# Re-ordering start-up and per-tile work across the Activation, Vector and Tensor queues of the gated cross-attention and routed FFN kernel

A Trainium2 kernel in raw Bass, reviewed for correctness before it was run.

## The reference

~~~python
import numpy as np
import jax
import jax.numpy as jnp
def _softmax(x, axis=-1):
    return jax.nn.softmax(x, axis=axis)
def _gelu(x):
    return jax.nn.gelu(x, approximate=True)
def _silu(x):
    return jax.nn.silu(x)
def _sigmoid(x):
    return jax.nn.sigmoid(x)
def _layernorm(x, axis=-1, eps=1e-05):
    m = jnp.mean(x, axis=axis, keepdims=True)
    v = jnp.var(x, axis=axis, keepdims=True)
    return (x - m) / jnp.sqrt(v + eps)
def _scatter_add(tgt, idx, src, axis=0):
    return tgt.at[idx].add(src)
def _segment_sum(src, seg, n):
    return jax.ops.segment_sum(src, seg, n)
kernel_name = 'mk_flamingo_gated_d1_seqx_r4_076500'
def setup_inputs(seed: int=0):
    np.random.seed(seed)
    _w = jnp.asarray
    def _rec_inputs():
        import jax
        import jax.numpy as jnp
        _rk = jax.random.key(seed)
        x = -7.109e-05 + 0.9999 * jax.random.normal(jax.random.fold_in(_rk, 1), (4, 512, 1024), jnp.float32)
        _lenS = 512 - jax.random.randint(jax.random.fold_in(_rk, 7), (4,), 0, max(1, 512 // 4) + 1, jnp.int32)
        _lenS2 = 64 - jax.random.randint(jax.random.fold_in(_rk, 8), (4,), 0, max(1, 64 // 4) + 1, jnp.int32)
        _ctx_4096P = jax.random.normal(jax.random.fold_in(_rk, 11), (4, 16, 1024), jnp.float32)
        _ctx_4096c = jax.random.dirichlet(jax.random.fold_in(_rk, 511), 0.3 * jnp.ones((16,), jnp.float32), (4, 64))
        _ctx_4096t = jnp.einsum('bsk,bkd->bsd', _ctx_4096c, _ctx_4096P)
        _ctx_4096t = _ctx_4096t * jax.lax.rsqrt(jnp.mean(jnp.square(_ctx_4096t)) + 1e-12) * 0.953939
        ctx_4096 = -2.6191e-05 + 0.999952 * (_ctx_4096t + 0.3 * jax.random.normal(jax.random.fold_in(_rk, 611), (4, 64, 1024), jnp.float32))
        _g = jax.random.normal(jax.random.fold_in(_rk, 9001), (2, 1), jnp.float32)
        _g = jnp.sign(_g) * jnp.maximum(jnp.abs(_g), 1.0) + (_g == 0) * 1.0
        g_xattn = _g[0]
        g_ffn = _g[1]
        return (x, ctx_4096, g_xattn, g_ffn)
    x, ctx_4096, g_xattn, g_ffn = _rec_inputs()
    def _L0_xattn_setup():
        import jax, jax.numpy as jnp
        import numpy as np
        TEXT_DIM = 1024
        FEATURE_DIM = 1024
        def _xavier_uniform(key, shape):
            fan_in, fan_out = (shape[1], shape[0])
            limit = float(np.sqrt(6.0 / (fan_in + fan_out)))
            return jax.random.uniform(key, shape, jnp.float32, -limit, limit)
        key = jax.random.key(seed)
        k1, k2, k3, k4 = jax.random.split(key, 4)
        text = jax.random.normal(k1, (8, 512, TEXT_DIM), jnp.float32)
        features = jax.random.normal(k2, (8, 144, FEATURE_DIM), jnp.float32)
        Wq = _xavier_uniform(k3, (FEATURE_DIM, TEXT_DIM))
        bq = jnp.zeros((FEATURE_DIM,), jnp.float32)
        Wk = _xavier_uniform(k4, (FEATURE_DIM, FEATURE_DIM))
        bk = jnp.zeros((FEATURE_DIM,), jnp.float32)
        return {'text': text, 'features': features, 'Wq': Wq, 'bq': bq, 'Wk': Wk, 'bk': bk}
    _L0_xattn_all = _L0_xattn_setup()
    _L0_xattn_in = {k: v for k, v in _L0_xattn_all.items() if k in ('Wq', 'bq', 'Wk', 'bk')}
    del _L0_xattn_all
    def _L0_ffn_setup():
        import jax, jax.numpy as jnp
        import numpy as np
        @jax.custom_vjp
        def ste_sign(w):
            return jnp.sign(w)
        def _ste_fwd(w):
            return (jnp.sign(w), w)
        def _ste_bwd(w, g):
            mask = ((w > -1) & (w < 1)).astype(g.dtype)
            return (g * mask,)
        ste_sign.defvjp(_ste_fwd, _ste_bwd)
        key = jax.random.key(seed)
        k = jax.random.split(key, 6)
        B, S, H, O, E = (4, 512, 1024, 1024, 8)
        return {'x': jax.random.normal(k[0], (B, S, H), dtype=jnp.float32), 'weight': jax.random.normal(k[1], (O, H), dtype=jnp.float32) * 0.02, 'bias': jax.random.normal(k[2], (O,), dtype=jnp.float32) * 0.02, 'gate_w': jax.random.normal(k[3], (E, H), dtype=jnp.float32) * 0.02, 'in_channel_scale': jax.random.normal(k[4], (E, H), dtype=jnp.float32), 'out_channel_scale': jax.random.normal(k[5], (E, O), dtype=jnp.float32)}
    _L0_ffn_all = _L0_ffn_setup()
    _L0_ffn_in = {k: v for k, v in _L0_ffn_all.items() if k in ('weight', 'bias', 'gate_w', 'in_channel_scale', 'out_channel_scale')}
    del _L0_ffn_all
    return {'x': x, 'ctx_4096': ctx_4096, 'g_xattn': g_xattn, 'g_ffn': g_ffn, 'L0_xattn_Wq': _L0_xattn_in['Wq'], 'L0_xattn_bq': _L0_xattn_in['bq'], 'L0_xattn_Wk': _L0_xattn_in['Wk'], 'L0_xattn_bk': _L0_xattn_in['bk'], 'L0_ffn_weight': _L0_ffn_in['weight'], 'L0_ffn_bias': _L0_ffn_in['bias'], 'L0_ffn_gate_w': _L0_ffn_in['gate_w'], 'L0_ffn_in_channel_scale': _L0_ffn_in['in_channel_scale'], 'L0_ffn_out_channel_scale': _L0_ffn_in['out_channel_scale']}
def reference(x, ctx_4096, g_xattn, g_ffn, L0_xattn_Wq, L0_xattn_bq, L0_xattn_Wk, L0_xattn_bk, L0_ffn_weight, L0_ffn_bias, L0_ffn_gate_w, L0_ffn_in_channel_scale, L0_ffn_out_channel_scale):
    import jax
    import jax.numpy as jnp
    def _L0_xattn_ref(text, features, Wq, bq, Wk, bk):
        import jax, jax.numpy as jnp
        import numpy as np
        TEXT_DIM = 1024
        FEATURE_DIM = 1024
        def _xavier_uniform(key, shape):
            fan_in, fan_out = (shape[1], shape[0])
            limit = float(np.sqrt(6.0 / (fan_in + fan_out)))
            return jax.random.uniform(key, shape, jnp.float32, -limit, limit)
        Q = jnp.einsum('btx,dx->btd', text, Wq) + bq
        K = jnp.einsum('bpx,dx->bpd', features, Wk) + bk
        scale = 1.0 / jnp.sqrt(jnp.asarray(K.shape[-1], K.dtype))
        scores = jnp.einsum('btd,bpd->btp', Q, K) * scale
        attn = jax.nn.softmax(scores, axis=-1)
        attended = jnp.einsum('btp,bpd->btd', attn, features)
        return attended
    def _L0_ffn_ref(x, weight, bias, gate_w, in_channel_scale, out_channel_scale):
        import jax, jax.numpy as jnp
        import numpy as np
        @jax.custom_vjp
        def ste_sign(w):
            return jnp.sign(w)
        def _ste_fwd(w):
            return (jnp.sign(w), w)
        def _ste_bwd(w, g):
            mask = ((w > -1) & (w < 1)).astype(g.dtype)
            return (g * mask,)
        ste_sign.defvjp(_ste_fwd, _ste_bwd)
        B, S, H = x.shape
        xf = x.reshape(-1, H)
        router_logits = xf @ gate_w.T
        routing = jax.nn.softmax(router_logits.astype(jnp.float32), axis=1).astype(x.dtype)
        in_scale = routing @ in_channel_scale
        out_scale = routing @ out_channel_scale
        wb = ste_sign(weight)
        out = xf * in_scale @ wb.T * out_scale + bias
        return out.reshape(B, S, -1)
    x = x + jnp.tanh(g_xattn[0]) * _L0_xattn_ref(_layernorm(x, axis=-1), ctx_4096, L0_xattn_Wq, L0_xattn_bq, L0_xattn_Wk, L0_xattn_bk)
    x = x + jnp.tanh(g_ffn[0]) * _L0_ffn_ref(_layernorm(x, axis=-1), L0_ffn_weight, L0_ffn_bias, L0_ffn_gate_w, L0_ffn_in_channel_scale, L0_ffn_out_channel_scale)
    return x
_drawn_inputs = setup_inputs
def setup_inputs(seed=0):
    import zlib
    import numpy as np
    out = dict(_drawn_inputs(seed))
    spreads = {'L0_xattn_bq': (0.0, 0.353), 'L0_xattn_bk': (0.0, 0.8)}
    factors = {'L0_ffn_bias': 8.0}
    for name, (base, spread) in spreads.items():
        noise = np.random.default_rng([zlib.crc32(name.encode()), seed]).standard_normal(out[name].shape)
        drawn = base * np.exp(spread * noise) if base else spread * noise
        out[name] = jnp.asarray(drawn.astype(out[name].dtype))
    for name, factor in factors.items():
        out[name] = (out[name] * factor).astype(out[name].dtype)
    return out
~~~

## The kernel before

This version passed the check below.

~~~python
import concourse.bass as bass
from concourse import mybir
from contextlib import ExitStack
class Steps:
    def __init__(self, eng, sem):
        self.eng, self.sem, self.count, self.loop = eng, sem, 0, 0
    def done(self, instruction):
        instruction.then_inc(self.sem, 1)
        self.count += 1
    def wait(self):
        self.eng.wait_ge(self.sem, self.loop + self.count)
def gated_cross_attention_and_routed_ffn(nc, x_rows, x_cols, ctx_rows, ctx_cols, g_xattn, g_ffn, wq_rows, bq_cols,
                                         wk_cols, bk_cols, w_cols, ffn_bias, gate_w, in_scale, out_scale, y_rows):
    f32, f32r = mybir.dt.float32, mybir.dt.float32r
    ALU, ACT, AX = mybir.AluOpType, mybir.ActivationFunctionType, mybir.AxisListType
    P = 128
    T, D = x_rows.shape
    NB, NC = ctx_rows.shape[0], ctx_rows.shape[1]
    E = gate_w.shape[0]
    CH = D // P
    NT = T // P
    TPB = NT // NB
    H = D // 2
    CW = D + E
    AW = CW // 3
    KW = P
    EPS = 1e-5
    SC = float(D) ** -0.5
    CTX = NB * NC
    LATER = (3, 4, 5, 6, 3, 5, 6, 5)
    GRP = 32
    ctx = ExitStack()
    with ctx:
        def sb(name, shape, dt=f32):
            return ctx.enter_context(nc.sbuf_tensor(name, shape, dt))
        def sem(name):
            return ctx.enter_context(nc.semaphore(name))
        wk_sb = sb("wk_sb", [P, CH * D])
        wq_sb = sb("wq_sb", [P, CH * D])
        ctxT = sb("ctxT", [P, CH, CTX])
        kT = sb("kT", [P, CH, CTX])
        kqg = sb("kqg", [P, NB * CH * KW])
        signT = sb("signT", [P, CH, D], f32r)
        w_stage = sb("w_stage", [P, 2, D])
        ctxs = sb("ctxs", [P, NB * CW], f32r)
        scales = sb("scales", [P, 2, D], f32r)
        x_sb = sb("x_sb", [P, 2, D])
        xT_sb = sb("xT_sb", [P, 2, CH, P])
        x1 = sb("x1", [P, 2, D])
        aT_hi = sb("aT_hi", [P, 2, CH, P], f32r)
        aT_lo = sb("aT_lo", [P, 2, CH, P], f32r)
        ident = sb("ident", [P, P])
        ones = sb("ones", [P, P])
        cbias = sb("cbias", [P, CTX])
        cacc = sb("cacc", [P, CTX])
        cgs = sb("cgs", [P, CTX // P, E])
        wq_mean = sb("wq_mean", [P, CH])
        nmean0 = sb("nmean0", [P, 1])
        ssq0 = sb("ssq0", [P, 1])
        eps_d = sb("eps_d", [P, 1])
        bqT = sb("bqT", [P, CH])
        bkT = sb("bkT", [P, CH])
        gates = sb("gates", [P, 2])
        tgates = sb("tgates", [P, 2])
        att_hi = sb("att_hi", [P, P], f32r)
        att_lo = sb("att_lo", [P, P], f32r)
        s_sb = sb("s_sb", [P, NC])
        e_sb = sb("e_sb", [P, NC])
        e2 = sb("e2", [P, 2, NC])
        route = sb("route", [P, 4, GRP])
        routeT = sb("routeT", [P, P], f32r)
        xgate = sb("xgate", [P, 2, E])
        logit = sb("logit", [P, E])
        eroute = sb("eroute", [P, E])
        hold = sb("hold", [P, 1])
        neg_half = sb("neg_half", [P, 1])
        st = sb("st", [P, 2, 6])
        mv0 = sb("mv0", [P, 2])
        mv1 = sb("mv1", [P, 2, 2])
        veps0 = sb("veps0", [P, 1])
        veps1 = sb("veps1", [P, 1])
        rstd0 = sb("rstd0", [P, 1])
        rstd1 = sb("rstd1", [P, 2])
        rfin = sb("rfin", [P, 2])
        nmax = sb("nmax", [P, 1])
        esum = sb("esum", [P, 1])
        erec = sb("erec", [P, 1])
        rmax = sb("rmax", [P, 1])
        rbias = sb("rbias", [P, 1])
        rsum = sb("rsum", [P, 1])
        rrec = sb("rrec", [P, 1])
        bank = [ctx.enter_context(nc.psum_tensor(f"bank{i}", [P, H], f32)) for i in range(8)]
        wk3 = wk_sb[:, :].rearrange("p (c d) -> p c d", c=CH)
        wq3 = wq_sb[:, :].rearrange("p (c d) -> p c d", c=CH)
        ctx_raw = wk_sb[:, 0:NB * CW].rearrange("p (b d) -> p b d", b=NB)
        scale_raw = wk_sb[:, NB * CW:NB * CW + 2 * D].rearrange("p (s d) -> p s d", s=2)
        bias_bc = wk_sb[:, NB * CW + 2 * D:NB * CW + 3 * D]
        junk = wk_sb[:, NB * CW + 3 * D:NB * CW + 3 * D + D // 2].bitcast(mybir.dt.bfloat16)
        x1b = wk_sb[:, 0:2 * D].rearrange("p (s d) -> p s d", s=2)
        a_sb = wk_sb[:, 2 * D:3 * D]
        os_sb = scale_raw
        y_sb = wq_sb[:, 0:2 * D].rearrange("p (s d) -> p s d", s=2)
        gw = x1[0:E, 1, :]
        w_raw = [buf[:, c, :] for buf in (w_stage, x1, w_stage, w_stage) for c in range(2)]
        kqg4 = kqg[:, :].rearrange("p (b c w) -> p b c w", b=NB, c=CH)
        gwT = kqg4[:, NB - 1, :, :]
        ctxs3 = ctxs[:, :].rearrange("p (b d) -> p b d", b=NB)
        gw_loaded = sem("gw_loaded")
        small_loaded = sem("small_loaded")
        ctxT_loaded = [sem(f"ctxT_loaded{c}") for c in range(CH)]
        wq_means = sem("wq_means")
        gwT_zero = sem("gwT_zero")
        kqb_made = sem("kqb_made")
        kqb_ready = sem("kqb_ready")
        ssq0_ready = sem("ssq0_ready")
        gates_copied = sem("gates_copied")
        wk_loaded = [sem(f"wk_loaded{c}") for c in range(CH)]
        wq_loaded = [sem(f"wq_loaded{c}") for c in range(CH)]
        ctx_loaded = [sem(f"ctx_loaded{i}") for i in range(2)]
        scale_loaded = sem("scale_loaded")
        bias_loaded = sem("bias_loaded")
        w_loaded = [sem(f"w_loaded{c}") for c in range(CH)]
        x_loaded = [sem(f"x_loaded{s}") for s in range(2)]
        xT_loaded = [sem(f"xT_loaded{s}") for s in range(2)]
        y_free = [sem(f"y_free{s}") for s in range(2)]
        consts = sem("consts")
        scale_zero = sem("scale_zero")
        gw_ready = sem("gw_ready")
        gwT_made = sem("gwT_made")
        gwT_ready = sem("gwT_ready")
        tanh_ready = sem("tanh_ready")
        k_made = sem("k_made")
        kT_act = sem("kT_act")
        kT_dve = sem("kT_dve")
        wq_centred = sem("wq_centred")
        kq_made = sem("kq_made")
        kq_act = sem("kq_act")
        kq_dve = sem("kq_dve")
        cacc_ready = sem("cacc_ready")
        cbias_made = sem("cbias_made")
        cbias_ready = sem("cbias_ready")
        cg_made = sem("cg_made")
        cg_ready = sem("cg_ready")
        ctx_hi = sem("ctx_hi")
        ctx_lo = sem("ctx_lo")
        scale_hi = sem("scale_hi")
        scale_lo = sem("scale_lo")
        sign_ready = sem("sign_ready")
        gb_ready = sem("gb_ready")
        act_steps = sem("act_steps")
        dve_steps = sem("dve_steps")
        pool_steps = sem("pool_steps")
        scores_made = sem("scores_made")
        rstd0_ready = sem("rstd0_ready")
        nmax_ready = sem("nmax_ready")
        exp_ready = sem("exp_ready")
        e2_ready = sem("e2_ready")
        attT_made = sem("attT_made")
        att_hi_ready = sem("att_hi_ready")
        att_lo_ready = sem("att_lo_ready")
        attended_made = sem("attended_made")
        x1_ready = sem("x1_ready")
        x1b_ready = sem("x1b_ready")
        veps1_ready = sem("veps1_ready")
        rstd1_ready = sem("rstd1_ready")
        rbias_ready = sem("rbias_ready")
        rexp_ready = sem("rexp_ready")
        route_ready = sem("route_ready")
        routeT_made = sem("routeT_made")
        route_hi = sem("route_hi")
        route_lo = sem("route_lo")
        is_made = sem("is_made")
        os_made = sem("os_made")
        os_ready = sem("os_ready")
        a_ready = sem("a_ready")
        aT_made = sem("aT_made")
        aT_hi_ready = sem("aT_hi_ready")
        aT_lo_ready = sem("aT_lo_ready")
        ffn_made = sem("ffn_made")
        scaled_ready = sem("scaled_ready")
        y_ready = sem("y_ready")
        block = ctx.enter_context(nc.Block())
        def half(h):
            return slice(h * H, (h + 1) * H)
        def pairs(eng, steps, per_pair, iteration):
            with eng.Fori(0, (NT - 4) // 2) as i:
                if steps is not None:
                    start, steps.loop = steps.count, i * per_pair
                for c in range(2):
                    iteration(2 * i + (2 + c), c, (2 * i + (3 + c)) // TPB)
                if steps is not None:
                    assert steps.count - start == per_pair, steps.count - start
                    steps.loop, steps.count = 0, start + per_pair * ((NT - 4) // 2)
        @block.sync
        def _(sp):
            sp.dma_start(gw, gate_w).then_inc(gw_loaded, 16)
            for c in range(CH):
                sp.dma_start(ctxT[:, c, :], ctx_cols[:, c, :]).then_inc(ctxT_loaded[c], 16)
                sp.dma_start(wk3[:, c, :], wk_cols[c * P:(c + 1) * P, :]).then_inc(wk_loaded[c], 16)
            for c in range(CH):
                sp.dma_start(wq3[:, c, :], wq_rows[c * P:(c + 1) * P, :]).then_inc(wq_loaded[c], 16)
            def load(t, s):
                sp.dma_start(xT_sb[:, s, :, :], x_cols[bass.ds(t * P, P), :, :]).then_inc(xT_loaded[s], 16)
                sp.dma_start(x_sb[:, s, :], x_rows[bass.ds(t * P, P), :]).then_inc(x_loaded[s], 16)
            for t in range(2):
                load(t, t)
            def load_w(c):
                sp.dma_start(w_raw[c], w_cols[c * P:(c + 1) * P, :]).then_inc(w_loaded[c], 16)
            sp.wait_ge(gwT_made, 1)
            for c in range(4):
                load_w(c)
            for c in (4, 5):
                sp.wait_ge(sign_ready, c - 3)
                load_w(c)
            sp.wait_ge(k_made, CH)
            def load_context(b0):
                for d in range(2):
                    sp.dma_start(ctx_raw[d * NC:(d + 1) * NC, b0:b0 + 2, 0:D],
                                 ctx_rows[b0:b0 + 2].rearrange("b p d -> p b d")).then_inc(ctx_loaded[b0 // 2], 16)
            load_context(0)
            sp.wait_ge(scale_zero, 1)
            for g in range(4):
                for n, src in enumerate((in_scale, out_scale)):
                    sp.dma_start(scale_raw[g * GRP:g * GRP + E, n, :], src).then_inc(scale_loaded, 16)
            for c in (6, 7):
                sp.wait_ge(sign_ready, c - 1)
                load_w(c)
            load_context(2)
            sp.dma_start(bias_bc, ffn_bias.rearrange("(a n) -> a n", a=1).to_broadcast([P, D])).then_inc(bias_loaded, 16)
            def load_into_used(t, s):
                sp.wait_ge(scores_made, t - 1)
                sp.wait_ge(x1_ready, t - 1)
                load(t, s)
            def store(t, s):
                for h in range(2):
                    sp.wait_ge(y_ready, 2 * t + (h + 1))
                    sp.dma_start(y_rows[bass.ds(t * P, P), half(h)], y_sb[:, s, half(h)]).then_inc(y_free[s], 16)
            load_into_used(2, 0)
            sp.wait_ge(kqb_made, CH)
            for s in range(2):
                sp.sem_inc(y_free[s], 16)
            load_into_used(3, 1)
            with sp.Fori(0, (NT - 4) // 2) as i:
                for c in range(2):
                    store(2 * i + c, c)
                    load_into_used(2 * i + (4 + c), c)
            for t in range(NT - 4, NT):
                store(t, t % 2)
            for s in range(2):
                sp.wait_ge(y_free[s], 32 * (NT // 2) + 16)
        @block.gpsimd
        def _(pool):
            steps = Steps(pool, pool_steps)
            steps.done(nc.gpsimd.memset(ident[:, :], 0.0))
            nc.gpsimd.memset(kqg4[:, :, :, NC + E:KW], 0.0)
            nc.gpsimd.memset(gwT[:, :, 0:NC], 0.0).then_inc(gwT_zero, 1)
            steps.wait()
            nc.gpsimd.affine_select(out=ident[:, :], in_=ident[:, :], compare_op=ALU.not_equal, fill=1.0, base=0,
                                    pattern=[[-1, P]], channel_multiplier=1).then_inc(consts, 1)
            nc.gpsimd.memset(ones[:, :], 1.0).then_inc(consts, 1)
            nc.gpsimd.memset(eps_d[:, :], EPS * D)
            nc.gpsimd.memset(neg_half[:, :], -0.5)
            nc.gpsimd.memset(route[:, :, :], 0.0).then_inc(consts, 1)
            pool.wait_ge(k_made, CH)
            nc.gpsimd.memset(scale_raw, 0.0).then_inc(scale_zero, 1)
            def x_rstd(t):
                pool.wait_ge(ssq0_ready, t + 1)
                steps.done(nc.gpsimd.tensor_tensor(veps0[:, :], ssq0[:, :], eps_d[:, :], ALU.add))
                steps.wait()
                nc.gpsimd.tensor_tensor(rstd0[:, :], veps0[:, :], neg_half[:, :], ALU.pow).then_inc(rstd0_ready, 1)
            def iteration(j, s, b=None, prev=True, cur=True, nxt=True):
                def add_up(h):
                    if h == 0:
                        pool.wait_ge(x1b_ready, j)
                    pool.wait_ge(scaled_ready, 2 * j + (h - 1))
                    nc.gpsimd.tensor_tensor(y_sb[:, 1 - s, half(h)], y_sb[:, 1 - s, half(h)],
                                            x1b[:, 1 - s, half(h)], ALU.add).then_inc(y_ready, 1)
                if prev:
                    add_up(0)
                    add_up(1)
                if nxt and not (isinstance(j, int) and j + 2 >= NT):
                    x_rstd(j + 2)
                if nxt:
                    pool.wait_ge(veps1_ready, j + 2)
                    nc.gpsimd.tensor_tensor(rstd1[:, 1 - s:2 - s], veps1[:, :], neg_half[:, :], ALU.pow)\
                      .then_inc(rstd1_ready, 1)
                    if prev:
                        pool.wait_ge(y_ready, 2 * j)
                    nc.gpsimd.tensor_tensor(x1b[:, 1 - s, :], x1[:, 1 - s, :], bias_bc, ALU.add).then_inc(x1b_ready, 1)
            pool.wait_ge(consts, 3)
            x_rstd(0)
            pool.wait_ge(rstd0_ready, 1)
            pool.wait_ge(scale_hi, 1)
            for g in (1, 3):
                if g == 3:
                    pool.wait_ge(scale_lo, 1)
                rows = slice(g * GRP, (g + 1) * GRP)
                nc.gpsimd.tensor_tensor(scales[rows, :, :], scale_raw[rows, :, :], scales[rows, :, :].bitcast(f32),
                                        ALU.subtract).then_inc(scale_lo, 1)
            pool.wait_ge(scale_lo, 2)
            pool.wait_ge(gb_ready, 1)
            iteration(-1, 1, prev=False, cur=False)
            iteration(0, 0, prev=False)
            iteration(1, 1)
            pairs(pool, steps, 2, iteration)
            iteration(NT - 2, 0)
            iteration(NT - 1, 1, nxt=False)
            iteration(NT, 0, cur=False, nxt=False)
        @block.scalar
        def _(act):
            act.dma_start(bqT[:, :], bq_cols).then_inc(small_loaded, 16)
            act.dma_start(bkT[:, :], bk_cols).then_inc(small_loaded, 16)
            act.dma_start(gates[:, 0:1], g_xattn.rearrange("(a n) -> a n", a=1).to_broadcast([P, 1])).then_inc(small_loaded, 16)
            act.dma_start(gates[:, 1:2], g_ffn.rearrange("(a n) -> a n", a=1).to_broadcast([P, 1])).then_inc(small_loaded, 16)
            steps = Steps(act, act_steps)
            for c in range(CH):
                act.wait_ge(wq_loaded[c], 16)
                nc.scalar.activation(signT[:, c, :], wq3[:, c, :], ACT.Copy, scale=1.0 / D,
                                     accum_out=wq_mean[:, c:c + 1]).then_inc(wq_means, 1)
            act.wait_ge(small_loaded, 64)
            nc.scalar.activation(tgates[:, :], gates[:, :], ACT.Tanh).then_inc(tanh_ready, 1)
            def x_statistics(t, s, out):
                act.wait_ge(x_loaded[s], 16 * (t // 2) + 16)
                steps.done(nc.scalar.activation(out, x_sb[:, s, :], ACT.Copy, scale=-1.0 / D,
                                                accum_out=nmean0[:, 0:1]))
                steps.wait()
                nc.scalar.activation(out, x_sb[:, s, :], ACT.Square, bias=nmean0[:, 0:1],
                                     accum_out=ssq0[:, 0:1]).then_inc(ssq0_ready, 1)
            for c in range(0, CH, 2):
                act.wait_ge(k_made, c + 1)
                nc.scalar.activation(kT[:, c, :], bank[c][:, 0:CTX], ACT.Identity, bias=bkT[:, c:c + 1]).then_inc(kT_act, 1)
            for m in range(CTX // P):
                act.wait_ge(cg_made, m + 1)
                nc.scalar.activation(cgs[:, m, :], bank[m][:, NC:NC + E], ACT.Copy).then_inc(cg_ready, 1)
            act.wait_ge(wq_means, CH)
            x_statistics(0, 0, signT[:, 0, :])
            def context_high(b):
                act.wait_ge(ctx_loaded[b // 2], 32)
                nc.scalar.activation(ctxs3[:, b, :], ctx_raw[:, b, :], ACT.Copy).then_inc(ctx_hi, 1)
            def signs(chunks):
                for n in chunks:
                    act.wait_ge(w_loaded[n], 16)
                    nc.scalar.activation(signT[:, n, :], w_raw[n], ACT.Sign).then_inc(sign_ready, 1)
            def kq_out(m, first, made, ready):
                act.wait_ge(made, m + 1)
                src = bank[m if first == 0 else LATER[m]][:, 0:2 * NC].rearrange("p (b n) -> p b n", b=2)
                nc.scalar.activation(kqg4[:, first:first + 2, m, 0:NC], src, ACT.Copy).then_inc(ready, 1)
            act.wait_ge(ssq0_ready, 1)
            signs(range(0, 2))
            kq_out(0, 0, kq_made, kq_act)
            signs(range(2, 4))
            kq_out(2, 0, kq_made, kq_act)
            signs(range(4, 6))
            kq_out(4, 0, kq_made, kq_act)
            act.wait_ge(cbias_made, 1)
            nc.scalar.activation(cbias[:, :], bank[7][:, 0:CTX], ACT.Copy, scale=SC).then_inc(cbias_ready, 1)
            act.wait_ge(scale_loaded, 16 * 8)
            nc.scalar.activation(scales[:, :, :], scale_raw, ACT.Copy).then_inc(scale_hi, 1)
            kq_out(6, 0, kq_made, kq_act)
            act.wait_ge(gates_copied, 1)
            context_high(0)
            context_high(1)
            kq_out(0, 2, kqb_made, kqb_ready)
            def iteration(j, s, b=None, prev=True, cur=True, nxt=True, kqb=0):
                if cur:
                    act.wait_ge(routeT_made, j + 1)
                    nc.scalar.activation(routeT[:, :], bank[2][:, 0:P], ACT.Copy).then_inc(route_hi, 1)
                if nxt:
                    act.wait_ge(nmax_ready, j + 2)
                    nc.scalar.activation(e_sb[:, :], s_sb[:, :], ACT.Exp, bias=nmax[:, 0:1],
                                         accum_out=esum[:, 0:1]).then_inc(exp_ready, 1)
                if kqb == 2:
                    kq_out(5, 2, kqb_made, kqb_ready)
                if cur:
                    for h in range(2):
                        act.wait_ge(os_made, 2 * j + (h + 1))
                        nc.scalar.activation(os_sb[:, s, half(h)], bank[h][:, :], ACT.Copy).then_inc(os_ready, 1)
                if kqb == 1:
                    kq_out(1, 2, kqb_made, kqb_ready)
                if nxt:
                    act.wait_ge(attT_made, j + 2)
                    nc.scalar.activation(att_hi[:, :], bank[7][:, 0:P], ACT.Copy).then_inc(att_hi_ready, 1)
                if kqb == 1:
                    kq_out(2, 2, kqb_made, kqb_ready)
                    context_high(2)
                    context_high(3)
                if kqb == 2:
                    kq_out(6, 2, kqb_made, kqb_ready)
                if cur:
                    for h in range(2):
                        act.wait_ge(aT_made, 2 * j + (h + 1))
                        nc.scalar.activation(aT_hi[:, s, h * CH // 2:(h + 1) * CH // 2, :],
                                             bank[3 + h][:, :].rearrange("p (c t) -> p c t", t=P), ACT.Copy)\
                          .then_inc(aT_hi_ready, 1)
                if kqb == 1:
                    for m in range(3, 5):
                        kq_out(m, 2, kqb_made, kqb_ready)
                if kqb == 2:
                    kq_out(7, 2, kqb_made, kqb_ready)
                if nxt and not (isinstance(j, int) and j + 2 >= NT):
                    x_statistics(j + 2, s, junk)
                if nxt:
                    act.wait_ge(rbias_ready, j + 2)
                    nc.scalar.activation(eroute[:, :], logit[:, :], ACT.Exp, bias=rbias[:, 0:1],
                                         scale=rstd1[:, 1 - s:2 - s], accum_out=rsum[:, 0:1]).then_inc(rexp_ready, 1)
            iteration(-1, 1, prev=False, cur=False, kqb=1)
            signs(range(6, CH))
            iteration(0, 0, prev=False, kqb=2)
            iteration(1, 1)
            pairs(act, steps, 2, iteration)
            iteration(NT - 2, 0)
            iteration(NT - 1, 1, nxt=False)
        @block.vector
        def _(dve):
            steps = Steps(dve, dve_steps)
            def mean_var(src, out):
                for h in range(2):
                    last = nc.vector.bn_stats(st[0:src.shape[0], h, :], src[:, half(h)])
                steps.done(last)
                steps.wait()
                nc.vector.memset(hold[:, :], 0.0)
                steps.done(nc.vector.bn_aggr(out, st[0:src.shape[0], :, :]))
                steps.wait()
            dve.wait_ge(gw_loaded, 16)
            mean_var(gw, mv0[0:E, :])
            nc.vector.tensor_scalar(gw, gw, mv0[0:E, 0:1], None, ALU.subtract).then_inc(gw_ready, 1)
            dve.wait_ge(gwT_zero, 1)
            dve.wait_ge(gwT_made, 1)
            turned = bank[7][:, 0:CH * E].rearrange("p (c e) -> p c e", e=E)
            for b in range(NB):
                last = nc.vector.tensor_copy(kqg4[:, b, :, NC:NC + E], turned)
            last.then_inc(gwT_ready, 1)
            for c in range(CH):
                dve.wait_ge(wq_means, c + 1)
                nc.vector.tensor_scalar(wq3[:, c, :], wq3[:, c, :], wq_mean[:, c:c + 1], None, ALU.subtract).then_inc(wq_centred, 1)
            dve.wait_ge(small_loaded, 64)
            for c in range(1, CH, 2):
                dve.wait_ge(k_made, c + 1)
                nc.vector.tensor_scalar(kT[:, c, :], bank[c][:, 0:CTX], bkT[:, c:c + 1], None, ALU.add).then_inc(kT_dve, 1)
            dve.wait_ge(kT_dve, CH // 2)
            dve.wait_ge(kT_act, CH // 2)
            for c in range(CH):
                if c == 0:
                    ins = nc.vector.tensor_scalar(cacc[:, :], kT[:, c, :], bqT[:, c:c + 1], None, ALU.mult)
                else:
                    ins = nc.vector.scalar_tensor_tensor(out=cacc[:, :], in0=kT[:, c, :], scalar=bqT[:, c:c + 1],
                                                         in1=cacc[:, :], op0=ALU.mult, op1=ALU.add)
                if c == CH - 1:
                    ins.then_inc(cacc_ready, 1)
                else:
                    steps.done(ins)
                    steps.wait()
            dve.wait_ge(cg_ready, CTX // P)
            for b in range(NB):
                rows = slice((b % 2) * NC, (b % 2 + 1) * NC)
                for d in range(2):
                    last = nc.vector.tensor_copy(ctx_raw[d * NC:(d + 1) * NC, b, D:CW], cgs[rows, b // 2, :])
            last.then_inc(gates_copied, 1)
            def context_low(b):
                dve.wait_ge(ctx_hi, b + 1)
                nc.vector.tensor_tensor(ctxs3[NC:P, b, :], ctx_raw[NC:P, b, :], ctxs3[NC:P, b, :].bitcast(f32),
                                        ALU.subtract).then_inc(ctx_lo, 1)
            def kq_out(m):
                dve.wait_ge(kq_made, m + 1)
                nc.vector.tensor_copy(kqg4[:, 0:2, m, 0:NC], bank[m][:, 0:2 * NC].rearrange("p (b n) -> p b n", b=2))\
                  .then_inc(kq_dve, 1)
            for m in range(1, CH, 2):
                if m == CH - 1:
                    context_low(0)
                kq_out(m)
            context_low(1)
            def iteration(j, s, b=None, prev=True, cur=True, nxt=True, first=False):
                n = 1 - s
                def scale_output(h):
                    dve.wait_ge(ffn_made, 2 * j + (h - 1))
                    nc.vector.scalar_tensor_tensor(out=y_sb[:, n, half(h)], in0=bank[5 + h][:, :],
                                                   scalar=rfin[:, n:n + 1], in1=os_sb[:, n, half(h)],
                                                   op0=ALU.mult, op1=ALU.mult).then_inc(scaled_ready, 1)
                def low_half(h):
                    dve.wait_ge(aT_hi_ready, 2 * j + (h + 1))
                    chunks = slice(h * CH // 2, (h + 1) * CH // 2)
                    nc.vector.tensor_tensor(aT_lo[:, s, chunks, :], bank[3 + h][:, :].rearrange("p (c t) -> p c t", t=P),
                                            aT_hi[:, s, chunks, :].bitcast(f32), ALU.subtract).then_inc(aT_lo_ready, 1)
                if nxt:
                    dve.wait_ge(scores_made, j + 2)
                    dve.wait_ge(rstd0_ready, j + 2)
                    steps.done(nc.vector.scalar_tensor_tensor(
                        out=s_sb[:, :], in0=bank[7][:, 0:NC], scalar=rstd0[:, 0:1],
                        in1=cbias[:, bass.ds(b * NC, NC)], op0=ALU.mult, op1=ALU.add))
                    nc.vector.tensor_copy(xgate[:, n, :], bank[7][:, NC:NC + E])
                    steps.wait()
                    nc.vector.reduce_max(nmax[:, :], s_sb[:, :], AX.X, negate=True).then_inc(nmax_ready, 1)
                if prev:
                    dve.wait_ge(y_free[n], 32 * ((j - 1) // 2) + 16)
                    scale_output(0)
                if cur:
                    dve.wait_ge(route_hi, j + 1)
                    nc.vector.tensor_tensor(routeT[NC:P, :], bank[2][NC:P, 0:P], routeT[NC:P, :].bitcast(f32),
                                            ALU.subtract).then_inc(route_lo, 1)
                if nxt:
                    dve.wait_ge(exp_ready, j + 2)
                    steps.done(nc.vector.reciprocal(erec[:, :], esum[:, :]))
                    steps.wait()
                    nc.vector.tensor_scalar(e2[:, :, :], e_sb[:, :].unsqueeze(1).to_broadcast([P, 2, NC]),
                                            erec[:, 0:1], tgates[:, 0:1], ALU.mult, ALU.mult).then_inc(e2_ready, 1)
                if cur:
                    for h in range(2):
                        dve.wait_ge(is_made, 2 * j + (h + 1))
                        nc.vector.scalar_tensor_tensor(out=a_sb[:, half(h)], in0=x1[:, s, half(h)],
                                                       scalar=mv1[:, s, 0:1], in1=bank[3 + h][:, :],
                                                       op0=ALU.subtract, op1=ALU.mult).then_inc(a_ready, 1)
                if nxt:
                    dve.wait_ge(att_hi_ready, j + 2)
                    nc.vector.tensor_tensor(att_lo[:, :], bank[7][:, 0:P], att_hi[:, :].bitcast(f32),
                                            ALU.subtract).then_inc(att_lo_ready, 1)
                if prev:
                    scale_output(1)
                if first:
                    context_low(2)
                    context_low(3)
                    dve.wait_ge(bias_loaded, 16)
                    nc.vector.tensor_scalar(bias_bc, bias_bc, tgates[:, 1:2], None, ALU.mult).then_inc(gb_ready, 1)
                if cur:
                    low_half(0)
                    low_half(1)
                if nxt:
                    dve.wait_ge(attended_made, j + 2)
                    if not (isinstance(j, int) and j < 1):
                        dve.wait_ge(x1b_ready, j)
                    for i in range(3):
                        cols = slice(i * AW, min((i + 1) * AW, D))
                        last = nc.vector.tensor_tensor(x1[:, n, cols], x_sb[:, n, cols],
                                                       bank[i][:, 0:cols.stop - cols.start], ALU.add)
                    last.then_inc(x1_ready, 1)
                    steps.done(nc.vector.tensor_tensor(logit[:, :], xgate[:, n, :], bank[2][:, D - 2 * AW:AW], ALU.add))
                    dve.wait_ge(x1_ready, j + 2)
                    mean_var(x1[:, n, :], mv1[:, n, :])
                    nc.vector.tensor_scalar(veps1[:, :], mv1[:, n, 1:2], EPS, None, ALU.add).then_inc(veps1_ready, 1)
                    steps.wait()
                    steps.done(nc.vector.reduce_max(rmax[:, :], logit[:, :], AX.X, negate=True))
                    steps.wait()
                    dve.wait_ge(rstd1_ready, j + 2)
                    nc.vector.tensor_scalar(rbias[:, :], rmax[:, :], rstd1[:, n:n + 1], None, ALU.mult)\
                      .then_inc(rbias_ready, 1)
                    nc.vector.tensor_scalar(rfin[:, n:n + 1], rstd1[:, n:n + 1], tgates[:, 1:2], None, ALU.mult)
                    dve.wait_ge(rexp_ready, j + 2)
                    steps.done(nc.vector.reciprocal(rrec[:, :], rsum[:, :]))
                    steps.wait()
                    nc.vector.tensor_scalar(route[:, :, 0:E], eroute[:, :].unsqueeze(1).to_broadcast([P, 4, E]),
                                            rrec[:, 0:1], None, ALU.mult).then_inc(route_ready, 1)
            dve.wait_ge(cbias_ready, 1)
            dve.wait_ge(tanh_ready, 1)
            iteration(-1, 1, 0, prev=False, cur=False, first=True)
            iteration(0, 0, 0, prev=False)
            iteration(1, 1, 0)
            pairs(dve, steps, 2 * 7, iteration)
            iteration(NT - 2, 0, NB - 1)
            iteration(NT - 1, 1, nxt=False)
            iteration(NT, 0, cur=False, nxt=False)
        @block.tensor
        def _(pe):
            pe.wait_ge(consts, 1)
            pe.wait_ge(gw_ready, 1)
            for c in range(CH):
                last = nc.tensor.transpose(bank[7][:, c * E:(c + 1) * E], gw[:, c * P:(c + 1) * P], ident[0:E, 0:E])
            last.then_inc(gwT_made, 1)
            for c in range(CH):
                pe.wait_ge(ctxT_loaded[c], 16)
                pe.wait_ge(wk_loaded[c], 16)
                for m in range(CH):
                    if c == 0 and m == 7:
                        pe.wait_ge(gwT_ready, 1)
                    last = nc.tensor.matmul(bank[m][:, 0:CTX], wk3[:, c, m * P:(m + 1) * P], ctxT[:, c, :],
                                            start=(c == 0), stop=(c == CH - 1))
                    if c == CH - 1:
                        last.then_inc(k_made, 1)
            for m in range(CTX // P):
                pe.wait_ge((kT_act, kT_dve)[m], 1)
                for c in range(CH):
                    last = nc.tensor.matmul(bank[m][:, 0:KW], ctxT[:, c, m * P:(m + 1) * P], gwT[:, c, :],
                                            start=(c == 0), stop=(c == CH - 1))
                last.then_inc(cg_made, 1)
            def kq(out, m, first, made):
                for c in range(CH):
                    last = nc.tensor.matmul(out[:, 0:2 * NC], wq3[:, c, m * P:(m + 1) * P],
                                            kT[:, c, first * NC:(first + 2) * NC], start=(c == 0), stop=(c == CH - 1))
                last.then_inc(made, 1)
            pe.wait_ge(kT_act, CH // 2)
            pe.wait_ge(kT_dve, CH // 2)
            pe.wait_ge(wq_centred, CH)
            pe.wait_ge(cg_ready, CTX // P)
            pe.wait_ge(consts, 3)
            for m in range(CH):
                if m == 4:
                    pe.wait_ge(cacc_ready, 1)
                    nc.tensor.matmul(bank[7][:, 0:CTX], ones[:, :], cacc[:, :], start=True, stop=True)\
                      .then_inc(cbias_made, 1)
                if m == 7:
                    pe.wait_ge(cbias_ready, 1)
                kq(bank[m], m, 0, kq_made)
            def kq_later(m):
                if LATER[m] in LATER[:m]:
                    pe.wait_ge(kqb_ready, max(k for k in range(m) if LATER[k] == LATER[m]) + 1)
                kq(bank[LATER[m]], m, 2, kqb_made)
            def ffn(t, s, quarters):
                for q in quarters:
                    h, part = q // 4, q % 4 // 2
                    if q % 4 == 0 and not (isinstance(t, int) and t < 1):
                        pe.wait_ge(scaled_ready, 2 * t + (h - 1))
                    if q < 2:
                        pe.wait_ge(aT_hi_ready, 2 * t + (q + 1))
                    if q == 2:
                        pe.wait_ge(aT_lo_ready, 2 * t + 2)
                    src = (aT_hi, aT_lo)[part]
                    for c in range(q % 2 * 4, q % 2 * 4 + 4):
                        last = nc.tensor.matmul(bank[5 + h][:, :], src[:, s, c, :], signT[:, c, half(h)],
                                                start=(part == 0 and c == 0), stop=(part == 1 and c == CH - 1))
                    if q % 4 == 3:
                        last.then_inc(ffn_made, 1)
            def iteration(j, s, b=None, prev=True, cur=True, nxt=True, kqb=0):
                n = 1 - s
                if prev:
                    ffn(j - 1, n, range(4))
                if nxt:
                    pe.wait_ge(xT_loaded[n], 16 * ((j + 1) // 2) + 16)
                    for c in range(CH):
                        last = nc.tensor.matmul(bank[7][:, 0:KW], xT_sb[:, n, c, :],
                                                kqg[:, bass.ds(b * (CH * KW) + c * KW, KW)],
                                                start=(c == 0), stop=(c == CH - 1))
                    last.then_inc(scores_made, 1)
                if prev:
                    ffn(j - 1, n, range(4, 5))
                if cur:
                    pe.wait_ge(route_ready, j + 1)
                    nc.tensor.transpose(bank[2][:, 0:P], route[:, :, :].rearrange("p g e -> p (g e)"), ident[:, :])\
                      .then_inc(routeT_made, 1)
                if prev:
                    ffn(j - 1, n, range(5, 6))
                if kqb == 2:
                    kq_later(5)
                    pe.wait_ge(scale_lo, 2)
                    pe.wait_ge(kqb_ready, 5)
                if cur:
                    pe.wait_ge(route_hi, j + 1)
                    pe.wait_ge(route_lo, j + 1)
                    for k, first, made in ((0, 3, is_made), (1, 0, os_made)):
                        for h in range(2):
                            nc.tensor.matmul(bank[first + h][:, :], routeT[:, :], scales[:, k, half(h)],
                                             start=True, stop=True).then_inc(made, 1)
                if kqb == 1:
                    kq_later(1)
                if nxt:
                    pe.wait_ge(e2_ready, j + 2)
                    nc.tensor.transpose(bank[7][:, 0:P], e2[:, :, :].rearrange("p a n -> p (a n)"), ident[:, :])\
                      .then_inc(attT_made, 1)
                if kqb == 1:
                    kq_later(2)
                if kqb == 2:
                    kq_later(6)
                if prev:
                    ffn(j - 1, n, range(6, 8))
                if cur:
                    for h in range(2):
                        pe.wait_ge(a_ready, 2 * j + (h + 1))
                        for c in range(CH // 2):
                            k = h * CH // 2 + c
                            last = nc.tensor.transpose(bank[3 + h][:, c * P:(c + 1) * P], a_sb[:, k * P:(k + 1) * P],
                                                       ident[:, :])
                        last.then_inc(aT_made, 1)
                if kqb == 2:
                    kq_later(7)
                if nxt:
                    pe.wait_ge(att_hi_ready, j + 2)
                    pe.wait_ge(att_lo_ready, j + 2)
                    if not (isinstance(j, int) and j < 0):
                        pe.wait_ge(os_ready, 2 * j + 2)
                    for i in range(3):
                        for part, src in enumerate((att_hi, att_lo)):
                            last = nc.tensor.matmul(bank[i][:, 0:AW], src[:, :], ctxs[:, bass.ds(b * CW + i * AW, AW)],
                                                    start=(part == 0), stop=(part == 1))
                    last.then_inc(attended_made, 1)
                if kqb == 1:
                    for m in range(3, 5):
                        kq_later(m)
            pe.wait_ge(kq_dve, 2)
            kq_later(0)
            pe.wait_ge(kq_act, CH // 2)
            pe.wait_ge(kq_dve, CH // 2)
            pe.wait_ge(ctx_lo, 1)
            iteration(-1, 1, 0, prev=False, cur=False, kqb=1)
            iteration(0, 0, 0, prev=False, kqb=2)
            pe.wait_ge(kqb_ready, CH)
            pe.wait_ge(sign_ready, CH)
            iteration(1, 1, 0)
            pe.wait_ge(ctx_lo, NB)
            pairs(pe, None, 0, iteration)
            iteration(NT - 2, 0, NB - 1)
            iteration(NT - 1, 1, nxt=False)
            iteration(NT, 0, cur=False, nxt=False)
def kernel(**inputs):
    import numpy as np
    import concourse.bacc as bacc
    from concourse.bass_utils import run_bass_kernel_spmd
    P = 128
    a = {k: np.asarray(v) for k, v in inputs.items()}
    x = a["x"].reshape(-1, a["x"].shape[-1])
    T, D = x.shape
    CH = D // P
    ctx = a["ctx_4096"]
    def columns(v):
        return v.reshape(CH, P, -1).transpose(1, 0, 2)
    arrays = {
        "x_rows": x,
        "x_cols": x.reshape(T // P, P, CH, P).transpose(0, 3, 2, 1).reshape(T, CH, P),
        "ctx_rows": ctx,
        "ctx_cols": columns(ctx.reshape(-1, D).T),
        "g_xattn": a["g_xattn"],
        "g_ffn": a["g_ffn"],
        "wq_rows": a["L0_xattn_Wq"],
        "bq_cols": columns(a["L0_xattn_bq"][:, None])[:, :, 0],
        "wk_cols": a["L0_xattn_Wk"].T,
        "bk_cols": columns(a["L0_xattn_bk"][:, None])[:, :, 0],
        "w_cols": a["L0_ffn_weight"].T,
        "ffn_bias": a["L0_ffn_bias"],
        "gate_w": a["L0_ffn_gate_w"],
        "in_scale": a["L0_ffn_in_channel_scale"],
        "out_scale": a["L0_ffn_out_channel_scale"],
    }
    nc = bacc.Bacc("TRN2", target_bir_lowering=False, num_devices=1)
    feeds, args = {}, []
    for name, v in arrays.items():
        v = np.ascontiguousarray(v)
        feeds[f"in_{name}"] = v
        args.append(nc.dram_tensor(f"in_{name}", v.shape, mybir.dt.from_np(v.dtype), kind="ExternalInput").ap())
    args.append(nc.dram_tensor("out_y", (T, D), mybir.dt.float32, kind="ExternalOutput").ap())
    gated_cross_attention_and_routed_ffn(nc, *args)
    r = run_bass_kernel_spmd(nc, [feeds], core_ids=[0])
    return r.results[0]["out_y"].reshape(a["x"].shape)
~~~

## The change

The change shortens the prologue and the per-tile critical path without altering any arithmetic. The Activation engine splits the last two context batches before the first tile. It also takes tile 1's statistics and the last two sign chunks inside that first step, where it would otherwise wait. The Vector engine produces the low part of the transposed routing before it scales the previous tile's output, so the Tensor engine can start the scale matmuls sooner. The Tensor engine starts each of the first two K·Wq products as soon as its own bank has been read out, rather than waiting for both.

~~~diff
--- before.py
+++ after.py
@@ -360,8 +360,10 @@
             act.wait_ge(gates_copied, 1)
             context_high(0)
             context_high(1)
             kq_out(0, 2, kqb_made, kqb_ready)
+            context_high(2)
+            context_high(3)
             def iteration(j, s, b=None, prev=True, cur=True, nxt=True, kqb=0):
                 if cur:
                     act.wait_ge(routeT_made, j + 1)
                     nc.scalar.activation(routeT[:, :], bank[2][:, 0:P], ACT.Copy).then_inc(route_hi, 1)
@@ -380,11 +382,11 @@
                 if nxt:
                     act.wait_ge(attT_made, j + 2)
                     nc.scalar.activation(att_hi[:, :], bank[7][:, 0:P], ACT.Copy).then_inc(att_hi_ready, 1)
                 if kqb == 1:
+                    x_statistics(1, 1, junk)
                     kq_out(2, 2, kqb_made, kqb_ready)
-                    context_high(2)
-                    context_high(3)
+                    signs(range(6, CH))
                 if kqb == 2:
                     kq_out(6, 2, kqb_made, kqb_ready)
                 if cur:
                     for h in range(2):
@@ -396,16 +398,15 @@
                     for m in range(3, 5):
                         kq_out(m, 2, kqb_made, kqb_ready)
                 if kqb == 2:
                     kq_out(7, 2, kqb_made, kqb_ready)
-                if nxt and not (isinstance(j, int) and j + 2 >= NT):
+                if nxt and not (isinstance(j, int) and not 0 <= j < NT - 2):
                     x_statistics(j + 2, s, junk)
                 if nxt:
                     act.wait_ge(rbias_ready, j + 2)
                     nc.scalar.activation(eroute[:, :], logit[:, :], ACT.Exp, bias=rbias[:, 0:1],
                                          scale=rstd1[:, 1 - s:2 - s], accum_out=rsum[:, 0:1]).then_inc(rexp_ready, 1)
             iteration(-1, 1, prev=False, cur=False, kqb=1)
-            signs(range(6, CH))
             iteration(0, 0, prev=False, kqb=2)
             iteration(1, 1)
             pairs(act, steps, 2, iteration)
             iteration(NT - 2, 0)
@@ -489,21 +490,23 @@
                         in1=cbias[:, bass.ds(b * NC, NC)], op0=ALU.mult, op1=ALU.add))
                     nc.vector.tensor_copy(xgate[:, n, :], bank[7][:, NC:NC + E])
                     steps.wait()
                     nc.vector.reduce_max(nmax[:, :], s_sb[:, :], AX.X, negate=True).then_inc(nmax_ready, 1)
+                if cur:
+                    dve.wait_ge(route_hi, j + 1)
+                    nc.vector.tensor_tensor(routeT[NC:P, :], bank[2][NC:P, 0:P], routeT[NC:P, :].bitcast(f32),
+                                            ALU.subtract).then_inc(route_lo, 1)
                 if prev:
                     dve.wait_ge(y_free[n], 32 * ((j - 1) // 2) + 16)
                     scale_output(0)
-                if cur:
-                    dve.wait_ge(route_hi, j + 1)
-                    nc.vector.tensor_tensor(routeT[NC:P, :], bank[2][NC:P, 0:P], routeT[NC:P, :].bitcast(f32),
-                                            ALU.subtract).then_inc(route_lo, 1)
                 if nxt:
                     dve.wait_ge(exp_ready, j + 2)
                     steps.done(nc.vector.reciprocal(erec[:, :], esum[:, :]))
                     steps.wait()
                     nc.vector.tensor_scalar(e2[:, :, :], e_sb[:, :].unsqueeze(1).to_broadcast([P, 2, NC]),
                                             erec[:, 0:1], tgates[:, 0:1], ALU.mult, ALU.mult).then_inc(e2_ready, 1)
+                if first:
+                    context_low(2)
                 if cur:
                     for h in range(2):
                         dve.wait_ge(is_made, 2 * j + (h + 1))
                         nc.vector.scalar_tensor_tensor(out=a_sb[:, half(h)], in0=x1[:, s, half(h)],
@@ -515,9 +518,8 @@
                                             ALU.subtract).then_inc(att_lo_ready, 1)
                 if prev:
                     scale_output(1)
                 if first:
-                    context_low(2)
                     context_low(3)
                     dve.wait_ge(bias_loaded, 16)
                     nc.vector.tensor_scalar(bias_bc, bias_bc, tgates[:, 1:2], None, ALU.mult).then_inc(gb_ready, 1)
                 if cur:
@@ -587,11 +589,12 @@
                 last.then_inc(made, 1)
             pe.wait_ge(kT_act, CH // 2)
             pe.wait_ge(kT_dve, CH // 2)
             pe.wait_ge(wq_centred, CH)
-            pe.wait_ge(cg_ready, CTX // P)
             pe.wait_ge(consts, 3)
             for m in range(CH):
+                if m < CTX // P:
+                    pe.wait_ge(cg_ready, m + 1)
                 if m == 4:
                     pe.wait_ge(cacc_ready, 1)
                     nc.tensor.matmul(bank[7][:, 0:CTX], ones[:, :], cacc[:, :], start=True, stop=True)\
                       .then_inc(cbias_made, 1)
~~~

## The check

The check is the build for the chip, then a run in the instruction-level simulator with its race detector on. The run must end, and the outputs must be finite and agree with the reference within bounds. The ways it can end:

A. it passes
B. a data race: two accesses to the same memory (SBUF, PSUM or DRAM) that nothing orders, a PSUM bank conflict among them
C. a semaphore race: a wait that different increments can meet, or an increment or clear that is not ordered with a wait and can change what the wait sees
D. deadlock or hang: instructions wait on each other for ever, whether the build finds the cycle, the simulator stops, or the run times out
E. NaN or inf turns up in an output or on the way
F. wrong values: finite, but they differ from the reference by more than the check allows
G. a read of memory that was never written or still holds another tile's data, or an access out of bounds
H. the build refuses the kernel: no space, an operand or instruction that the hardware rules do not allow, or a check of the builder such as low-precision accumulation
I. the chip stops the program with an error

## The review, before the run

**`context_high(2)` and `context_high(3)` before the first step.** They wait for `ctx_loaded[1] >= 32`. SP issues `load_context(2)` after `sp.wait_ge(sign_ready, c - 1)` with values 5 and 6, and `signs(range(4, 6))` gives these earlier on Activation. SP waits for nothing later, so there is no cycle. The gate columns of all four batches are complete at `gates_copied`, which Activation has already waited for.

**`context_low(2)` ahead of `att_lo`.** It waits for `ctx_hi >= 3`, which Activation now raises before its first `Exp`. `ctx_lo` still rises in order, and PE still waits for 1 and then `NB`.

**Aliases in `wk_sb`.**
- `ctx_raw` is 0:4128, `scale_raw` 4128:6176, `bias_bc` 6176:7200 and `junk` 7200:7712.
- `x1b` (0:2048) is written by Pool after `gb_ready`, which follows `context_low(3)`.
- `a_sb` (2048:3072) overlaps batch 2 and the tail of batch 1. Vector writes it in iteration 0, after it has waited for `ctx_hi` 4.
- The earlier `junk` write still follows the last read of `wk3`. That order runs through `kT_dve`, PE and `kq_made`.

**`x_statistics(1, 1, junk)`.** This place deserves the least trust, because `nmean0`, `ssq0` and `rstd0` have one slot each.
- Overwriting `ssq0` needs Pool's tile 0 read to be done. Activation has passed `nmax_ready >= 1`. Vector raised that after `rstd0_ready >= 1`, which Pool raised after reading `ssq0`.
- Overwriting `rstd0` needs Vector's tile 0 read to be done. Pool's `x_rstd(1)` waits for `ssq0_ready >= 2`, which now comes after `nmax_ready` 1. Vector's `steps.wait()` puts the `rstd0` read before that increment.
- `x_sb[:, 1, :]` is reloaded only after `x1_ready >= 2`, which needs iteration 0's `att_hi`, later on Activation.

**The new guard.** `not 0 <= j < NT - 2` skips j = -1 and j = 14 and runs 0 and 1. Symbolic trips run through the short-circuit. Tiles 0 to 15 are each measured once. `act_steps` reaches 4 before the loop and takes 2 per pair, so the assertion holds.

**Signs 6 and 7.** `w_loaded[6]` and `w_loaded[7]` depend on `sign_ready` 5 and 6. They overwrite `w_stage` slots whose signs 4 and 5 are done. PE reads `signT` after `sign_ready >= CH`.

**`kqb_ready` order.** Activation still drains m = 0 to 7 in order. `LATER` reuses bank 3 after count 1, bank 5 after 3 and then 6, and bank 6 after 4. Iteration 0 waits for 5 before using banks 3 and 4.

**`routeT` low part before `scale_output(0)`.**
- Before `routeT_made`, PE needs `scaled_ready` 2j-3 and 2j-2, both from earlier Vector iterations. Waiting for `route_hi` first therefore closes no cycle.
- Bank 5 is rewritten by `ffn(j)` only after `scaled_ready >= 2j - 1`.
- The is/os matmuls that start earlier cause writes to `os_sb[:, s]`, while `scale_output` reads `os_sb[:, n]`.
- Bank 2 is overwritten by the attended matmul after `att_lo_ready`, which is later in Vector's order. Pool's `add_up` counts are unchanged.

**Per-bank `cg_ready`.**
- `kq(bank[0])` waits for 1 and `kq(bank[1])` for 2. Activation reads bank m for increment m+1. Starting bank 0 while Activation reads bank 1 is safe: the Trainium skill's PSUM page puts collisions within one bank and quadrant.
- `gwT` overlaps only batch 3 of `kqg`, which the later `kq_out(…, 2, …)` writes after `cg_made` 2. Banks 2 to 6 are covered by the `kT_act` and `kT_dve` waits, and bank 7 by these and the `cbias_ready` wait.

**End of the run.** At j = 15, `route_hi` 16 needs only `ffn(14)` quarters 0 to 4 and `route_ready` 16. At j = 16 only the two scalings remain.

**Operands and numerics.** No shape, dtype or formula changes. Each moved split has both operands starting at partition 64, so the quadrant hazard on the skill's VectorE page does not arise. No buffer is newly read before it is written.

Chances: A 93%, B 3%, C 1%, D 1.5%, E 0.3%, F 0.6%, G 0.3%, H 0.2%, I 0.1%.

Forecast: A

## The result

The version passed the check.

## Which parts matter

Each of these was run through the same check:

- the change without its part at lines 364 to 364 (from `def iteration(j, s, b=None, prev=True, cur=True, nxt=True, kqb=0):`) of the kernel before: deadlocked ("DeadlockException: Deadlock detected! / simulate(): machine quiescent with 64 timeline(s) still parked — deadlock: /   core 0 I-111: parked on SemWait { wait: SyncWait { sync_type: semaphore, id: 186, ant_name: Some("x1_ready"), wait_mode: sem_ge_imm, wait_value: Some(1), wait_reg: None }, receive_overhead_ns: 0 }")
- the change without its part at lines 493 to 500 (from `if prev:`) of the kernel before: passed the check
- the change without its part at lines 519 to 594 (from `context_low(2)`) of the kernel before: failed with a data race ("RaceCondition: Single-core race (core 0) / READ(ctxs) without proper synchronization with prior op WRITE(ctxs) which is DVE instruction #49, but this READ is only synchronized with DVE instructions through #48. / Prior Instruction I-689 : DVE TensorTensor wait:S[ctx_hi]>=3 out=[dt.float32r@ctxs_set+266256:[[4128, 64], [1, 1032]]] in=[dt.float32@wk_sb_set+526352:[[8192, 64], [1, 1032]], dt.float32@ctxs_set+266256:[[4128, 64], [1, 1032]]] op=AluOpType.subtract  update:S[ctx_lo]++1")

## Why

**Context split, high part.** Activation now runs `context_high(2)` and `context_high(3)` after `kq_out(0, 2, kqb_made, kqb_ready)`. Their data wait, `act.wait_ge(ctx_loaded[b // 2], 32)`, is met by two DMAs of 16. SP issues those after `sign_ready` 6, which `signs(range(4, 6))` gives earlier on Activation.

The run without these two lines decides their role. The old calls under `kqb == 1` were still removed, so `ctx_hi` ends at 2. On Vector, `context_low(2)` stands in `iteration(-1)` after `e2` and before `att_lo`, and it waits for `ctx_hi` 3. Activation has no later increment, so this is a missing increment and not a cycle. Vector stops there and never adds up `x1`. The printed parked wait, `x1_ready` with value 1, fits SP's `load_into_used(2, 0)`. Vector's own wait for that value comes later than the place where it stopped.

**Context split, low part.** The run without lines 519 to 594 keeps the old `context_low(2)` beside the new one.
- Counting Vector instructions from 1 and leaving out waits, `context_low(1)` is 43. `iteration(-1)` then gives 44 to 46 for scores, gates and maximum, 47 for the reciprocal and 48 for `e2`.
- The new `context_low(2)` is 49, `att_lo` is 50 and the second `context_low(2)` is 51.
- The reported write is #49. Its `ctxs` offset minus 64 × 4128 is 2064, which is batch 2.
- The message does not name the reader, but the second copy fits. It reads batch 2 in place. Through `att_hi_ready` and `attT_made`, Vector knows that `e2_ready` (#48) has happened, and it has no wait for `ctx_lo`.

Two further consequences of the copy were not run. It would subtract the low part, instead of the high part, from the raw context. It would also bring `ctx_lo` to `NB` before `context_low(3)`.

**Tile 1 statistics.** `x_statistics(1, 1, junk)` follows Activation's wait for `nmax_ready` 1.
- Vector raises `nmax_ready` after `rstd0_ready` 1, which Pool raises after reading `ssq0`. Vector's `steps.wait()` puts its own read of `rstd0` before it too.
- `act.wait_ge(ssq0_ready, 1)` ends tile 0's use of `nmean0`.
- Placed before that `nmax_ready` wait, the statistics could overwrite `ssq0` under Pool (not run).
- The guard `not 0 <= j < NT - 2` stops tile 1 from being measured twice. A second measurement would put `ssq0_ready` one ahead of Pool's `t + 1` (not run).

**Signs 6 and 7.** SP loads them after `sign_ready` 5 and 6, both raised before `iteration(-1)` on Activation.

**Routing low part.** The run with the old order passed, so both orders pass the check. No count or buffer depends on which comes first.

**Per-bank `cg_ready`.** `pe.wait_ge(cg_ready, m + 1)` lets bank 0 be rewritten once its own gate columns are copied, while bank 1 may still be read. A wait for `m` would let PE write a bank that Activation is reading (not run).

**Not settled.** No run isolates the statistics move with its guard, the sign move or the per-bank wait. The last run also restored the old `cg_ready` wait, and the doubled call alone explains its failure. For these parts only the two passing runs that contain them (the whole version and the one with the old routing order) and the reading above speak. No timing is shown, so a gain in speed is open.

## On a chip

The pass does not show real engine timing or that the new order is faster; no chip run is shown. One changed overlap, PE writing bank 0 while Activation reads bank 1, should be clean on a chip, because the Trainium skill's PSUM page reports different banks running without a collision. The other orders rest on the semaphores in the code.

## The review in hindsight

The forecast was right. Its closest reading was at the place it trusted least, though no run isolates that part: it followed `x_statistics(1, 1, junk)` back through `nmax_ready`, `rstd0_ready` and `ssq0_ready`, and so ordered both single-slot values against their tile 0 readers. It then counted that the new guard measures each tile once.

It also tied `context_low(2)` to `ctx_hi >= 3` and to the earlier Activation calls. The deadlock in the run without those calls confirms that dependency.

There are two small gaps. It listed `nmean0` among the single slots but gave an order only for `ssq0` and `rstd0`; the line that closes it is `act.wait_ge(ssq0_ready, 1)`. It also said that `ctx_lo` "still rises in order", without stating that each batch must be split exactly once. The in-place subtraction and PE's wait for `NB` both rest on that, and the race in the last run shows the cost of a second call.

## What to carry to other kernels

When a call that increments a semaphore is moved, check both ends of the move and count the calls. With the new call missing, a later wait was never met; with the old call left in, an in-place step was issued twice on one engine, and its second read fits the reported race with its first write. When work that fills a single-slot buffer moves earlier, find the wait already passed at the new place and follow it back to the last reader of the old value. A pass in both orders does not show which order is faster; a claim of speed needs a timing.
